# A change to a kernel

A Trainium2 kernel in raw Bass. Each change is traced through the code before it is run; then its result is given, and at the end why.

## The inputs

The reference program's inputs, by name, type and shape:

~~~text
x: float32 [50000, 128]
src: int32 [25000]
dst: int32 [25000]
L0_gnn_W1: float32 [128, 256]
L0_gnn_b1: float32 [256]
L0_gnn_W2: float32 [256, 128]
L0_gnn_b2: float32 [128]
L1_gnn_W_msg: float32 [128, 128]
L1_gnn_b_msg: float32 [128]
L1_gnn_W_att: float32 [256, 1]
L1_gnn_b_att: float32 [1]
L1_gnn_W_ih: float32 [384, 128]
L1_gnn_b_ih: float32 [384]
L1_gnn_W_hh: float32 [384, 128]
L1_gnn_b_hh: float32 [384]
L1_gnn_gamma: float32 [128]
L1_gnn_beta: float32 [128]
~~~

## The kernel

This version passes the check below. Parts that the changes do not touch are left out, as marked.

~~~python
from contextlib import ExitStack
import concourse.bass as bass
import numpy as np
from concourse import mybir
N = 50000
E = 25000
D = 128
P = 128
J = 4
GN = J * P
NG = -(-N // GN)
NP = NG * GN
NT = NG * J
TAIL = N - (NG - 1) * GN
U = 4
KEPT = 58
FREE = NG - KEPT
# ... lines 18 to 33 left out
GATES_OF_SLOT = [len(range(first, LATE + 2, 4)) for first in (4, 2)]
GATES = sum(GATES_OF_SLOT)
# ... lines 36 to 50 left out
class Mode:
# ... lines 52 to 55 left out
    def gathered(self, n, g):
        per_group = 16 * self.landings
        return g.dma(4, self.landings) + per_group * n * groups_of_slot(g.slot(4), 4)
# ... lines 59 to 63 left out
class Group:
    def __init__(self, i, c, kept=None, unroll=U):
        self.i, self.c, self.unroll = i, c, unroll
        self.index = i * unroll + c
        self.fixed = isinstance(i, int)
        self.kept = self.index >= FREE if self.fixed else kept
    def slot(self, k):
        return self.c % k
# ... lines 72 to 75 left out
    def pair(self):
        return self.i * (self.unroll // 2) + self.c // 2
    def gate_early(self):
        return self.c % 2 == 0 and not (self.fixed and not 2 <= self.index < LATE + 2)
# ... lines 80 to 89 left out
    def dma(self, k, n=1):
        return self.i * (16 * n * (self.unroll // k)) + 16 * n * (self.c // k + 1)
    def dma_freed(self, k, n=1):
        return self.i * (16 * n * (self.unroll // k)) + 16 * n * (self.c // k)
class Turn(Group):
    def __init__(self, i, c):
        super().__init__(i, c, unroll=8)
        self.turn = self.index
    def quads(self):
        return self.i * 2 + (self.c // 4 + 1)
    def quads_freed(self):
        return self.i * 2 + (self.c // 4 - 1)
    def half(self):
        return self.c // 4 % 2
    def closes(self):
        return self.c % 4 == 3 or self.fixed and self.turn == NG - 1
    def by_dve(self):
        return self.c % 8 == 7 or self.fixed and self.turn >= SHARED_FROM and self.c % 2 == 1
    def written_by_dve(self):
        if self.fixed:
            return sum(turn_at(t).by_dve() for t in range(self.turn + 1))
        return self.i + (self.c // 8 + 1)
    def written_by_act(self):
        if self.fixed:
            return self.turn + 1 - self.written_by_dve()
        return self.i * 7 + (self.c // 8 * 7 + self.c % 8 + 1)
    def in_quad(self):
        return [Turn(self.i, self.c - back) for back in range(self.c % 4, -1, -1)]
    def before(self):
        return Turn(self.i, self.c - 8)
def turn_at(turn):
    return Turn(*divmod(turn, 8))
SHARED_FROM = NG - 8
Y_FIRST = 6
PAIRS_READ = FREE // 2
PAIRS_ALL = NG // 2
def last_stage_pairs():
    read, held = 0, 0
    for q in range(PAIRS_ALL):
        if ((2 * q + 1) * PAIRS_READ + PAIRS_ALL) // (2 * PAIRS_ALL) > read:
            yield read, read
            read += 1
        else:
# ... lines 133 to 138 stand in the diff
    for u, sem in enumerate(slots):
        eng.wait_ge(sem, 16 * n * len(range(u, groups, len(slots))))
def wait(eng, sem, value):
    if isinstance(value, int) and value <= 0:
        return
    eng.wait_ge(sem, value)
def in_register(eng, value):
    return value if isinstance(value, int) else eng.to_reg(value)
def run_pass(eng, step, lag, kept_only=False, unroll=U):
    def at(i, u, kept=None):
        def group_of(stage_lag):
            g = Group(i, u - stage_lag, kept, unroll)
            return None if g.fixed and not (FREE if kept_only else 0) <= g.index < NG else g
        return group_of
    first, border, last = -(-(lag + unroll) // unroll), FREE // unroll, NG // unroll
    if not kept_only:
        for t in range(first * unroll):
            step(at(t // unroll, t % unroll))
        with eng.Fori(first, border) as i:
            for u in range(unroll):
                step(at(i, u, False))
    for t in range(border * unroll, (border + first) * unroll):
        step(at(t // unroll, t % unroll))
    with eng.Fori(border + first, last) as i:
        for u in range(unroll):
# ... lines 164 to 183 stand in the diff
        def sb(name, shape, dt=F32):
            return ctx.enter_context(nc.sbuf_tensor(name, shape, dt))
        def sem(name):
            return ctx.enter_context(nc.semaphore(name))
        def sems(name, k):
            return [sem(f"{name}{u}") for u in range(k)]
        XP = nc.dram_tensor("XP", [NG // 2, P, 2, J * D], F32).ap()
        G2 = nc.dram_tensor("G2", [NG // 2, P, 2, J * D], F32).ap()
        MT = nc.dram_tensor("MT", [NG // 2, P, 2, J * DM], F32).ap()
        SUM = nc.dram_tensor("SUM", [NG // 2, P, 2, J * D], F32).ap()
        SUMM = nc.dram_tensor("SUMM", [NG // 2, P, 2, J * DM], F32).ap()
        OWN = nc.dram_tensor("OWN", [NG, P, J * D], F32).ap()
        YT = nc.dram_tensor("YT", [NG // 2, P, 2, GN], F32).ap()
        HT = nc.dram_tensor("HT", [FREE // 2, P, 2, GN], F32).ap()
        HN = nc.dram_tensor("HN", [FREE, P, GN], F32).ap()
        HR = nc.dram_tensor("HR", [NG, P, GN], F32).ap()
# ... lines 200 to 210 left out
        def half_of_pair(table, g):
            return table[bass.ds(g.pair(), 1), :, g.c % 2:g.c % 2 + 1, :].rearrange("a p b n -> (a p) (b n)")
        def pair_of_table(table, pair):
            return table[pair:pair + 1].rearrange("a p b n -> (a p) (b n)")
        def row_of_group(table, g):
            return table[bass.ds(g.index, 1)].rearrange("a j p -> a (j p)").to_broadcast([P, GN])
        bank = [ctx.enter_context(nc.psum_tensor(f"bank{b}", [P, 512], F32)) for b in range(8)]
# ... lines 218 to 220 left out
        after = sb("after", [P, P])
        iota_b = sb("iota_b", [P, BACK + WIDE])
        part_n = sb("part_n", [P, 1])
        w12_sb = sb("w12_sb", [P, GN])
        w1_sb = w12_sb[:, 0:2 * P]
        w2_sb = w12_sb[:, 2 * P:GN].rearrange("p (h d) -> p h d", h=2)
# ... lines 227 to 270 left out
        bn = sb("bn", [P, 8])
# ... lines 272 to 278 left out
        keep = sb("keep", [P, KEPT * GN])
        def kept(g, at=0, n=GN):
            return keep[:, bass.ds((g.index - FREE) * GN + at, n)]
# ... lines 282 to 330 left out
        page_of = [J * DM if 2 <= u < 10 else GN for u in range(28)]
        page_at = [sum(page_of[:u]) for u in range(28)]
        room = sb("room", [P, sum(page_of)])
        pages = [room[:, at:at + n] for at, n in zip(page_at, page_of)][::-1]
        def pairs_from(page, n):
            return [room[:, page_at[page] + 2 * k * GN:page_at[page] + 2 * (k + 1) * GN] for k in range(n)]
        def halves(rows):
            return [pair[:, u * GN:(u + 1) * GN] for pair in rows for u in range(2)]
        def names(*counts):
            left = iter(pages)
            return [[next(left)[:, 0:GN] for _ in range(n)] for n in counts]
        s_pair = pairs_from(24, 2) + pairs_from(22, 1) + pairs_from(20, 1) + pairs_from(4, 1)
        a_x, a_xb, a_t, a_T, a_h0, a_h1, a_g, a_r, a_xt, a_dq = names(4, 4, 2, 2, 2, 2, 4, 4, 2, 2)
        n_r, n_z, n_T, n_h = names(4, 4, 4, 4)
        n_m = pages[18:26]
        n_gr = [page[:, 0:GN] for page in pages[16:18]]
        AD_ALL = DSQ
        c_y, c_ad, c_h, c_hn, c_a, c_r, c_z, c_t, (c_sq,) = names(4, 4, 4, 4, 2, 2, 2, 2, 1)
# ... lines 349 to 356 stand in the diff
        oh_ready = sem("oh_ready")
        oh_used = sem("oh_used")
        steps_ready = sem("steps_ready")
        deg_plus = sem("deg_plus")
        rooted = sem("rooted")
        coarse = sem("coarse")
        c_rows = sem("c_rows")
        starts_sb = sem("starts_sb")
        windows = sem("windows")
        windows_f = sem("windows_f")
        windows_T = sem("windows_T")
        held_steps = sem("held_steps")
        run_steps = sem("run_steps")
# ... lines 370 to 375 left out
        x_in, s_st = sems("x_in", 4), sems("s_st", 4) + sems("sst_oiny", 4)
        s_done, s_half, kept_in = sem("s_done"), sem("s_half"), sem("kept_in")
        landed = sems("landed", 4)
        a_st = sems("a_st", 4)
        a_oh, a_agg, a_xbs, a_own, a_trc, a_hid, a_relu, a_out, a_gs, a_rs = (
            sem("a_" + k) for k in "oh agg xb own trc hid relu out g r".split())
        a_xin, dq_st = sems("a_xin", 2), sem("dq_st")
        own_st = sems("own_st_in", 4)
        n_in, n_yst, n_mst = own_st, sems("n_yst", 4), sems("mst_ost", 8)
        n_oh, n_agg, n_zz, n_s6, n_sd, n_dq, n_var, n_root, n_rs, n_yy, n_tr, n_trc, n_mm, n_mc, n_adt, n_ad, n_hn, n_hk = (
            sem("n_" + k) for k in "oh agg zz s6 sd dq var root rs yy tr trc mm mc adt ad hn hk".split())
        h_st, ad_st = sems("h_st", 4), sem("ad_st")
        c_iny, c_ina, h_in = sems("c_iny", 4), sems("c_ina", 4), sems("h_in", 4)
        c_sgs, c_oh, c_agg, c_aT, c_pr, c_pz, c_pi, c_rs, c_zs, c_t1, c_t2, c_ns, c_ds, c_zd, c_hh, c_sqs = (
            sem("c_" + k) for k in "sg oh agg aT pr pz pi rs zs t1 t2 ns d zd hh sqs".split())
# ... lines 391 to 397 stand in the diff
        W_LOADS = 15
        CONSTS = 15
        ROUND = 16 * FREE // 4
        HELD = FREE // 2
        ALL = NG // 2
        s_in = x_in + [ad_st]
        X_ROUND = 16 * HELD // 5
        def scaled_stored(k):
            return 16 * len(range(k, ALL, 5)) if k < 5 else 0
        def wait_scaled_stored(eng):
            for k in range(5):
                eng.wait_ge(s_st[k], scaled_stored(k))
        def wait_written(eng, g):
            if g.by_dve():
                wait(eng, o_dve, g.written_by_dve() + NG)
            else:
                wait(eng, o_oo, g.written_by_act())
# ... lines 415 to 420 stand in the diff
            flag = sp.value_load(slow_i[0:1, 0:1], min_val=0, max_val=1)
            with sp.If(flag > 0):
                stored()
                sp.wait_ge(gen["tables"], 2 + 4 * (n + 1))
                with sp.Fori(0, ALL) as q:
                    for half in range(2):
                        sp.dma_start(table[bass.ds(q, 1), :, half:half + 1, :].rearrange("a p b n -> (a p) (b n)"), zeros[:, 0:J * width])\
                          .then_inc(gen["clear"], 16)
            stored()
        def general_pool(pool, n, rows, sums, width):
            q = gen
            flag = pool.value_load(slow_i[0:1, 0:1], min_val=0, max_val=1)
            with pool.If(flag > 0):
                pool.wait_ge(q["clear"], 16 * NG * (n + 1))
                last_row = pool.to_reg(NP - 1)
                with pool.Fori(0, ET) as t:
# ... lines 437 to 451 left out
        def general_act(act):
            q = gen
            with act.Fori(0, ET) as t:
                act.wait_ge(q["msg"], t + 1)
                nc.scalar.activation(e_att[:, 1:2], e_att[:, 0:1], ACT.Sigmoid).then_inc(q["att"], 1)
        def general_tensor(pe, n, width):
            q = gen
            with pe.Fori(0, ET) as t:
# ... lines 460 to 463 left out
        def general_vector(dve, n, width):
# ... lines 465 to 469 left out
            with dve.Fori(0, ET) as t:
# ... lines 471 to 503 left out
        def _(sp):
# ... lines 505 to 517 left out
            def load_pair(q):
                sp.dma_start(s_pair[q % 5], pair_of_table(x, q)).then_inc(s_in[q % 5], 16)
            for q in range(3):
                load_pair(q)
            for q in range(HELD, ALL):
                sp.dma_start(keep[:, (2 * q - FREE) * GN:(2 * q + 2 - FREE) * GN], pair_of_table(x, q)).then_inc(kept_in, 16)
# ... lines 524 to 527 left out
            for q in range(ALL + 3):
# ... lines 529 to 531 left out
                if q >= 3:
# ... lines 533 to 536 left out
                    sp.dma_start(pair_of_table(XP, done), s_pair[done % 5]).then_inc(s_st[done % 5], 16)
# ... lines 538 to 540 left out
            def conv(group_of):
# ... lines 542 to 546 left out
                if (g := group_of(0)) and not g.kept:
                    k = g.slot(4)
                    wait(sp, a_xbs, g.index if g.fixed and g.index < 4 else g.freed(4))
                    sp.dma_start(a_x[k], half_of_pair(x, g)).then_inc(x_in[k], 16)
# ... lines 551 to 561 left out
            def norm(group_of):
                if g := group_of(0):
                    k = g.slot(4)
                    wait(sp, n_zz, g.freed(4))
                    if g.fixed and g.index < 4:
                        wait(sp, n_agg, g.index)
                    sp.dma_start(n_r[k], group_of_table(OWN, g)).then_inc(n_in[k], 16)
                if g := group_of(6):
                    k = g.slot(4)
                    wait(sp, n_trc, g.done())
                    sp.dma_start(half_of_pair(YT, g), n_T[k]).then_inc(n_yst[k], 16)
                if g := group_of(8):
                    k = g.slot(8)
                    wait(sp, n_mc, g.done())
                    sp.dma_start(half_of_pair(MT, g), n_m[k][:]).then_inc(n_mst[k], 16)
                    if not g.kept:
                        wait(sp, n_hk, g.done())
                        sp.dma_start(group_of_table(HN, g), n_h[g.slot(4)]).then_inc(h_st[g.slot(4)], 16)
                    if g.gate_early() and not (g.fixed and g.index >= LATE):
                        gate_store(g)
            def gate_store(g):
                wait(sp, gr_copied, NG + g.gate())
# ... lines 584 to 586 left out
            for k in range(2):
                sp.wait_ge(n_yst[k], 16)
                sp.dma_start(c_y[k], half_of_pair(YT, Group(0, k))).then_inc(c_iny[k], 16)
# ... lines 590 to 593 left out
            sp.dma_start(ad_rows[whole * P:NT, :], n_h[3][0:AD_CHUNKS[-1], whole * P:GN]).then_inc(ad_st, 16)
            def stored():
# ... lines 596 to 598 left out
                wait_all_dmas(sp, n_mst)
                sp.wait_ge(ad_st, X_ROUND + 32)
                wait_all_dmas(sp, h_st, 1, FREE)
            gate_store(Group(LATE // 8, LATE % 8, unroll=8))
            sp.wait_ge(n_yy, NG)
            sp.wait_ge(ad_st, X_ROUND + 32)
            for k in range(4):
                sp.dma_start(c_ad[k], AD[k:k + 1].rearrange("a j p -> a (j p)").to_broadcast([P, GN])).then_inc(c_ina[k], 16)
            general_clear(sp, 2, SUMM, DM, stored)
            def gru(group_of):
                if g := group_of(0):
                    k = g.slot(4)
                    if not (g.fixed and g.index < 4):
                        wait(sp, c_sgs, g.freed(4))
                        sp.dma_start(c_ad[k], row_of_group(AD, g)).then_inc(c_ina[k], 16)
                    if g.gate_early():
                        wait(sp, gr_copied, NG + GATES + g.gate() - 2)
                        sp.dma_start(c_gr[g.gate_slot()], group_of_table(HR, g)).then_inc(gr_moved[g.gate_slot()], 16)
                if g := group_of(2):
                    k = g.slot(4)
                    wait(sp, c_ds, g.freed(4))
                    wait(sp, c_pz, g.freed(4))
                    if not (g.fixed and g.index < 2):
                        sp.dma_start(c_y[k], half_of_pair(YT, g)).then_inc(c_iny[k], 16)
                    if not g.kept:
                        wait(sp, c_t1, g.freed(4))
                        sp.dma_start(c_hn[k], group_of_table(HN, g)).then_inc(h_in[k], 16)
                if (g := group_of(7)) and not g.kept:
                    k = g.slot(4)
                    wait(sp, c_hh, g.done())
                    sp.dma_start(half_of_pair(HT, g), c_h[k]).then_inc(h_st[k], 16)
# ... lines 630 to 654 stand in the diff
            nc.gpsimd.iota(col_h[:], [[1, NT], [0, 2]], base=0, channel_multiplier=0, **exact).then_inc(consts, 1)
            nc.gpsimd.iota(col_s[:], [[1, NT + 1]], base=-1, channel_multiplier=0, **exact).then_inc(consts, 1)
            nc.gpsimd.iota(bound_c[:, 0:1], [[0, 1]], base=FAST_COLS[0][0], channel_multiplier=GN, **exact).then_inc(consts, 1)
            nc.gpsimd.iota(bound_c[:, 1:2], [[0, 1]], base=FAST_COLS[1][0], channel_multiplier=GN, **exact).then_inc(consts, 1)
            nc.gpsimd.iota(bound_c[:, 2:3], [[0, 1]], base=FAST_COLS[2][0], channel_multiplier=GN, **exact).then_inc(consts, 1)
            nc.gpsimd.iota(bound_r[:, 0, :], [[GN, NG]], base=FAST_COLS[0][0], channel_multiplier=0, **exact).then_inc(consts, 1)
            nc.gpsimd.iota(bound_r[:, 1, :], [[GN, NG]], base=FAST_COLS[1][0], channel_multiplier=0, **exact).then_inc(consts, 1)
            nc.gpsimd.iota(bound_r[:, 2, :], [[GN, NG]], base=FAST_COLS[2][0], channel_multiplier=0, **exact).then_inc(consts, 1)
            nc.gpsimd.memset(ones[:], 1.0).then_inc(consts, 1)
            nc.gpsimd.iota(iota_b[:], [[1, BACK + WIDE]], base=-BACK, channel_multiplier=0, **exact).then_inc(consts, 1)
            nc.gpsimd.iota(part_n[:], [[0, 1]], base=0, channel_multiplier=1, **exact).then_inc(consts, 1)
            nc.gpsimd.memset(win_one[:], 1.0).then_inc(consts, 1)
            for w, (at, n) in enumerate(FAST_COLS):
                last = nc.gpsimd.memset(inside_c[:, w:w + 1], float(n))
# ... lines 669 to 715 left out
            def norm_rows_stored():
                wait_all_dmas(pool, n_yst)
                wait_all_dmas(pool, n_mst)
                pool.wait_ge(n_agg, NG)
            pool.wait_ge(ready, 1)
            pool.wait_ge(dinv_ready, 5)
            for part, rows in enumerate(AD_CHUNKS):
                nc.gpsimd.dma_start(dq_rows[part * P:part * P + rows, :], spare[3][0:rows, part * P:(part + 1) * P]).then_inc(dq_st, 16)
            pool.wait_ge(dq_st, 16 * len(AD_CHUNKS))
            gathers(0, xp_rows, SUM, sum_rows, D, a_agg, scaled_rows_stored)
            gathers(1, g2_rows, SUM, sum_rows, D, n_agg, conv_rows_stored)
            gathers(2, mt_rows, SUMM, summ_rows, DM, c_agg, norm_rows_stored)
            pool.wait_ge(bn_ok, 2)
# ... lines 729 to 741 stand in the diff
            act.wait_ge(oh_ready, 1)
            for n in range(BATCHES):
                slot = n % OH_SLOTS
                wait(act, oh_used, n + 1 - OH_SLOTS)
                for c in range(2 * STEPPED):
                    at = 2 * (n * PAIRS + PAIRS - STEPPED) + c
                    last = nc.scalar.activation(step_hi[:, slot, c, 0:NT + 1], col_s[:], ACT.Sign, bias=hi_s[:, at:at + 1])
                last.then_inc(steps_ready, 1)
            nc.scalar.activation(p_q[0][:, 0:1], eps_sb[:, 0:1], ACT.Sqrt)
            act.wait_ge(w_loaded, 16 * W_LOADS)
            act.wait_ge(deg_plus, 1)
            nc.scalar.activation(root[:, 0:FIRST_COLS], deg[:, 0:FIRST_COLS], ACT.Sqrt).then_inc(rooted, 1)
            act.wait_ge(dinv_ready, 1)
            for q in range(ALL):
# ... lines 756 to 761 left out
                for half in range(2):
# ... lines 763 to 770 left out
                    for j in range(3 if q >= HELD else 0, J):
                        to = s_pair[q % 5][:, (half * J + j) * D:(half * J + j + 1) * D]
                        at = ((index - FREE) * J + j) * D
                        last = nc.scalar.activation(to, keep[:, at:at + D] if q >= HELD else to,
# ... lines 775 to 799 left out
            def norm(group_of):
                g = group_of(7)
                if g and not (g.fixed and g.index >= LATE):
# ... lines 803 to 807 left out
                if (g := group_of(3)) and not (g.fixed and g.index >= OWN_ROWS):
                    k = g.slot(4)
                    wait(act, n_rs, g.done())
                    wait(act, n_mst[g.slot(8)], g.dma_freed(8))
                    for j in range(J):
                        last = nc.scalar.activation(n_m[g.slot(8)][:, j * DM:j * DM + D], n_z[k][:, j * D:(j + 1) * D], ACT.Identity,
# ... lines 814 to 821 left out
            def hidden(g):
                k = g.slot(4)
                wait(act, n_hn, g.done())
                if not g.kept:
                    wait(act, h_st[k], g.dma_freed(4))
                nc.scalar.activation(kept(g) if g.kept else n_h[k], bank[6 + g.gate_slot()][:], ACT.Copy).then_inc(n_hk, 1)
                if g.gate_early() and not (g.fixed and g.index >= LATE):
                    reset_gate(g)
            def reset_gate(g):
# ... lines 831 to 833 left out
                nc.scalar.activation(n_gr[k], bank[7 - k][:], ACT.Copy).then_inc(gr_copied, 1)
            def norm_end():
                late = [Group(index // 8, index % 8, unroll=8) for index in range(LATE, NG)]
                hidden(late[0])
                wait_all_dmas(act, h_st, 1, FREE)
# ... lines 839 to 845 left out
                wait_all_dmas(act, n_mst)
                wait_all_dmas(act, h_st, 1, FREE)
                for k in range(2):
                    act.wait_ge(gr_moved[k], rows_stored(k) + 16 * GATES_OF_SLOT[k])
            def gru(group_of, mode):
                if g := group_of(4):
                    k = g.slot(2)
                    wait(act, c_pz, g.done())
# ... lines 854 to 859 left out
                if g := group_of(2):
                    k = g.slot(2)
                    wait(act, c_agg, g.done())
                    wait(act, c_pz, g.freed(2))
                    nc.scalar.activation(c_a[k], bank[k][:], ACT.Copy).then_inc(c_aT, 1)
                if g := group_of(3):
                    k = g.slot(2)
                    wait(act, c_pr, g.done())
                    wait(act, c_hh, g.freed(2))
                    nc.scalar.activation(c_r[k], bank_r[k][:], ACT.Sigmoid, bias=brz_sb[:, 0:1]).then_inc(c_rs, 1)
                if g := group_of(0):
                    k = g.slot(4)
                    wait(act, c_ina[k], g.dma(4))
                    wait(act, landed[k], mode.gathered(2, g))
                    wait(act, c_oh, g.freed(2))
# ... lines 875 to 878 left out
                if (g := group_of(2)) and g.gate_early():
                    k = g.gate_slot()
                    wait(act, gr_moved[k], rows_stored(k) + 16 * GATES_OF_SLOT[k] + g.gate_dma())
                    nc.scalar.activation(bank_r[0][:], c_gr[k], ACT.Copy).then_inc(gr_copied, 1)
                if g := group_of(5):
                    k = g.slot(4)
                    if g.fixed and g.index == NG - 1:
                        nc.scalar.activation(p_q[0][:, 0:1], eps_sb[:, 0:1], ACT.Sqrt)
                    wait(act, c_hh, g.done())
                    wait(act, c_sqs, g.done() - 1)
                    n = TAIL if g.fixed and g.index == NG - 1 else GN
                    nc.scalar.activation(c_sq[:, 0:n], kept(g, 0, n) if g.kept else c_h[k], ACT.Square,
                                         accum_out=hsq[:, bass.ds(g.index, 1)]).then_inc(c_sqs, 1)
            def batch_root():
                act.wait_ge(bn_v, 1)
                nc.scalar.activation(bn[:, 3:4], bn[:, 2:3], ACT.Sqrt, bias=eps_sb[:, 1:2]).then_inc(bn_r, 1)
                act.wait_ge(c_hh, NG)
                wait_all_dmas(act, h_st, 2, FREE)
            def final(turn_of):
                if (g := turn_of(0)) and g.closes():
                    k = g.half()
                    wait(act, o_var, g.quads())
                    nc.scalar.activation(p_q[k][:], p_v[k][:], ACT.Sqrt, bias=eps_sb[:, 0:1], scale=1.0 / D).then_inc(o_root, 1)
# ... lines 902 to 911 stand in the diff
                run_pass(act, conv, 4)
                conv_stored()
                run_pass(act, norm, 6, unroll=8)
                norm_end()
# ... lines 916 to 922 stand in the diff
                run_pass(act, norm, 6, unroll=8)
# ... lines 924 to 930 stand in the diff
            def link(ins):
                count[0] += 1
                ins.then_inc(dchain, 1)
                dve.wait_ge(dchain, count[0])
            nc.vector.memset(batt_sb[:, 1:2], 0.0)
            nc.vector.memset(eps_sb[:, 0:1], LN_EPS)
            link(nc.vector.memset(eps_sb[:, 1:2], BN_EPS))
            dve.wait_ge(loaded, 32)
            nc.vector.tensor_scalar(hi_i[:], dst_e[:], 7, None, ALU.logical_shift_right)
            link(nc.vector.tensor_scalar(lo_i[:], dst_e[:], P - 1, None, ALU.bitwise_and))
            nc.vector.tensor_scalar(hi_s[:], hi_i[:], -1.0, 0.5, ALU.mult, ALU.add).then_inc(oh_ready, 1)
            nc.vector.tensor_copy(hi_f.rearrange("p n b -> p (n b)"), hi_i[:])
            link(nc.vector.tensor_copy(lo_f.rearrange("p n b -> p (n b)"), lo_i[:]))
# ... lines 944 to 1000 left out
            def in_one_row(t, first, last):
                return t[q].rearrange("p w e -> p (w e)")[:, first:last]
# ... lines 1003 to 1056 left out
            for q in range(HELD, ALL):
                dve.wait_ge(s_st[q % 5], 16 * (q // 5))
                for half in range(2):
                    for j in range(3):
                        at = ((2 * q + half - FREE) * J + j) * D
                        column = (2 * q + half) * J + j
                        last = nc.vector.tensor_scalar(s_pair[q % 5][:, (half * J + j) * D:(half * J + j + 1) * D], keep[:, at:at + D],
# ... lines 1064 to 1076 left out
            def conv(group_of, mode):
# ... lines 1078 to 1089 left out
                if g := group_of(1):
                    k = g.slot(2)
                    wait(dve, a_xin[k], g.dma(2, 2))
# ... lines 1093 to 1104 left out
                if g := group_of(1):
                    k = g.slot(4)
                    if not g.kept:
                        wait(dve, x_in[k], g.dma(4) + X_ROUND)
                    wait(dve, a_rs, g.freed(4))
                    nc.vector.tensor_tensor(by_tile(a_xb[k]), by_tile(kept(g) if g.kept else a_x[k]), row_b2, ALU.add).then_inc(a_xbs, 1)
# ... lines 1111 to 1113 left out
            def norm(group_of, mode):
                if g := group_of(2):
                    k = g.slot(4)
                    wait(dve, n_in[k], g.dma(4) + 16 * groups_of_slot(k, 4))
# ... lines 1118 to 1132 left out
                if (g := group_of(3)) and g.fixed and g.index >= OWN_ROWS:
                    k = g.slot(4)
                    wait(dve, n_rs, g.done())
                    wait(dve, n_mst[g.slot(8)], g.dma_freed(8))
# ... lines 1137 to 1142 left out
                if g is None or g.fixed and g.index >= NG - 7:
                    g = group_of(8)
                    if g and g.fixed and g.index < NG - 7:
# ... lines 1146 to 1181 left out
            def norm_stored():
                wait_all_dmas(dve, n_yst)
                wait_all_dmas(dve, n_mst)
                wait_all_dmas(dve, h_st, 1, FREE)
                dve.wait_ge(n_hk, NG)
            def gru(group_of, mode):
                if g := group_of(1):
# ... lines 1189 to 1194 left out
                    last.then_inc(c_oh, 1)
                if g := group_of(3):
                    k = g.slot(2)
                    wait(dve, c_rs, g.done())
                    if not g.kept:
                        wait(dve, h_in[g.slot(4)], g.dma(4))
                    nc.vector.scalar_tensor_tensor(c_t[k], kept(g) if g.kept else c_hn[g.slot(4)], bhh_sb[:, 2:3], c_r[k],
                                                   ALU.add, ALU.mult).then_inc(c_t1, 1)
                    wait(dve, c_t1, g.done())
                    wait(dve, c_pi, g.done())
                    nc.vector.tensor_tensor(c_t[k], c_t[k], bank_n[k][:], ALU.add).then_inc(c_t2, 1)
                if g := group_of(4):
                    k = g.slot(2)
                    n = TAIL if g.fixed and g.index == NG - 1 else GN
# ... lines 1209 to 1215 left out
                    if not g.kept:
                        wait(dve, h_st[g.slot(4)], g.dma_freed(4) + ROUND)
                        wait(dve, c_sqs, g.freed(4))
                    h = kept(g, 0, n) if g.kept else c_h[g.slot(4)]
                    nc.vector.scalar_tensor_tensor(h, d, 1.0, t, ALU.mult, ALU.add,
                                                   accum_out=hsum[:, bass.ds(g.index, 1)]).then_inc(c_hh, 1)
                    if n < GN:
                        nc.vector.memset(kept(g, n, GN - n), 0.0)
            def batch_map():
                dve.wait_ge(c_sqs, NG)
                dve.wait_ge(c_hh, NG)
                nc.vector.tensor_reduce(bn[:, 0:1], hsum[:], AX_X, ALU.add)
                link(nc.vector.tensor_reduce(bn[:, 1:2], hsq[:], AX_X, ALU.add))
                link(nc.vector.scalar_tensor_tensor(bn[:, 4:5], bn[:, 0:1], -1.0 / N, bn[:, 0:1], ALU.mult, ALU.mult))
                link(nc.vector.tensor_tensor(bn[:, 4:5], bn[:, 4:5], bn[:, 1:2], ALU.add))
                nc.vector.tensor_scalar(bn[:, 2:3], bn[:, 4:5], 0.0, 1.0 / N, ALU.max, ALU.mult).then_inc(bn_v, 1)
                nc.vector.tensor_scalar(bn[:, 7:8], bn[:, 0:1], -1.0 / N, None, ALU.mult)
                dve.wait_ge(bn_r, 1)
                link(nc.vector.reciprocal(bn[:, 4:5], bn[:, 3:4]))
                link(nc.vector.tensor_tensor(bn[:, 5:6], gb_sb[:, 0:1], bn[:, 4:5], ALU.mult))
                nc.vector.scalar_tensor_tensor(bn[:, 6:7], bn[:, 5:6], bn[:, 7:8], gb_sb[:, 1:2], ALU.mult, ALU.add).then_inc(bn_ok, 1)
                wait_all_dmas(dve, h_st, 2, FREE)
            def final(turn_of):
                if g := turn_of(2):
                    wait(dve, o_tr, g.done())
# ... lines 1241 to 1244 left out
                if (m := turn_of(3)) and m.closes():
                    k = m.half()
                    wait(dve, o_s6, m.done())
                    for turn in Turn(m.i, m.c // 4 * 4 + 3).in_quad()[2:]:
                        wait_bank_written(dve, turn)
# ... lines 1250 to 1252 left out
                    nc.vector.tensor_tensor(p_v[k][:], part[2], part[5], ALU.add)
                    wait(dve, o_sd, m.i * 4 + (m.c // 4 * 2 + 1))
                    nc.vector.tensor_tensor(p_d[k][:], p_d[k][:], p_d[k][:], ALU.mult).then_inc(o_sd, 1)
                    wait(dve, o_sd, m.i * 4 + (m.c // 4 * 2 + 2))
                    nc.vector.scalar_tensor_tensor(p_v[k][:], p_d[k][:], D / 4.0, p_v[k][:], ALU.mult, ALU.add).then_inc(o_var, 1)
                if (e := turn_of(4)) and e.closes():
                    k = e.half()
                    wait(dve, o_root, e.quads())
                    nc.vector.reciprocal(p_r[k][:], p_q[k][:]).then_inc(o_dq, 1)
                    wait(dve, o_dq, e.quads())
                    nc.vector.scalar_tensor_tensor(p_m[k][:], p_s[k][:], -0.5, p_r[k][:], ALU.mult, ALU.mult).then_inc(o_rs, 1)
                    by_dve = [turn for turn in e.in_quad() if turn.by_dve()]
                    if by_dve:
# ... lines 1266 to 1275 stand in the diff
            with dve.If(flag > 0):
                general_tables()
                general_vector(dve, 0, D)
                wait_scaled_stored(dve)
                run_pass(dve, lambda group_of: conv(group_of, SLOW), 5)
                general_vector(dve, 1, D)
                conv_stored()
                run_pass(dve, lambda group_of: norm(group_of, SLOW), 8, unroll=8)
                general_vector(dve, 2, DM)
# ... lines 1285 to 1291 stand in the diff
                run_pass(dve, lambda group_of: conv(group_of, FAST), 5)
                conv_stored()
                run_pass(dve, lambda group_of: norm(group_of, FAST), 8, unroll=8)
# ... lines 1295 to 1301 stand in the diff
            pe.wait_ge(consts, CONSTS)
            for w in range(W):
                last = nc.tensor.matmul(bank[1][0:NG, w:w + 1], ended[:, w, :], ones[:, 0:1], start=True, stop=True)
            last.then_inc(coarse, 1)
            for n in range(BATCHES + 1):
                slot = n % OH_SLOTS
                pairs, tested = (PAIRS, PAIRS - STEPPED) if n < BATCHES else (REST, REST)
                pe.wait_ge(oh_ready, n + 2)
                for b in range(tested):
                    for c in range(2):
                        last = nc.tensor.matmul(bank[0][:, 0:NT], oh_lo[:, slot, b, :, c], oh_hi[:, slot, b, :, c],
                                                start=n == 0 and b + c == 0, stop=n == BATCHES and b == pairs - 1 and c == 1,
                                                skip_group_check=True)
# ... lines 1315 to 1351 left out
            def conv(group_of, mode):
                if g := group_of(1):
# ... lines 1354 to 1361 left out
                    if g.fixed and g.index == 0:
# ... lines 1363 to 1383 left out
            def recurrent(g):
                if g.c % 2:
                    wait(pe, n_hk, g.freed(1))
                else:
                    wait(pe, gr_copied, NG + min(g.gate() - 1, GATES) if g.fixed else NG + g.gate() - 1)
                nc.tensor.matmul(bank[6 + g.gate_slot()][:], whh_sb[:, 2 * D:3 * D], n_T[g.slot(4)], start=True, stop=True).then_inc(n_hn, 1)
                if g.gate_early() and not (g.fixed and g.index >= LATE):
# ... lines 1391 to 1394 left out
            def norm(group_of, mode):
                if g := group_of(0):
# ... lines 1397 to 1400 left out
                    for j, parts in enumerate(mode.parts):
                        for i, (w, at) in enumerate(parts):
                            first = w * mode.wide + at
                            last = nc.tensor.matmul(bank[k][:, j * D:(j + 1) * D], onehot[k][:, first:first + P],
# ... lines 1405 to 1407 left out
                if g and g.fixed and g.index >= NG - 3:
# ... lines 1409 to 1422 left out
            def products(g):
                y = n_T[g.slot(4)]
                wait(pe, n_trc, g.done())
                if not (g.fixed and g.index >= LATE):
# ... lines 1427 to 1442 left out
            def gru(group_of, mode):
                g = group_of(0)
                if g and g.fixed and g.index == 0 and mode is FAST:
# ... lines 1446 to 1450 left out
                if g := group_of(3):
                    k = g.slot(2)
                    y, a = c_y[g.slot(4)], c_a[k]
                    early_part = mode is FAST and g.fixed and g.index < 2
                    wait(pe, c_iny[g.slot(4)], g.dma(4))
                    if g.gate_early():
                        wait(pe, gr_copied, NG + GATES + g.gate())
# ... lines 1458 to 1468 left out
                    nc.tensor.matmul(bank_z[k][:], wc_sb[:, D:2 * D], a, start=False, stop=True).then_inc(c_pz, 1)
                if g := group_of(1):
                    k = g.slot(2)
                    wait(pe, c_aT, g.freed(2))
                    wait(pe, c_oh, g.done())
                    wait(pe, landed[g.slot(4)], mode.gathered(2, g))
                    for w, (at, n) in enumerate(mode.cols):
                        last = nc.tensor.matmul(bank[k][:, at:at + n], gath[g.slot(4)][:, w, 0:D], onehot[k][:, at:at + n],
                                                start=True, stop=True)
                    last.then_inc(c_agg, 1)
                    if g.fixed and g.index == 0:
                        busy(4, 7, 3 * D)
            def gru_end():
# ... lines 1482 to 1488 stand in the diff
                    tile = slice(j * P, (j + 1) * P)
                    last = nc.tensor.matmul(out_bank[:, tile], rows[:, tile], ident[:], is_transpose=True,
                                            start=first and j == 0, stop=not first and j == J - 1, skip_group_check=True)
                return last
            def final(turn_of):
# ... lines 1494 to 1503 stand in the diff
                general_tensor(pe, 0, D)
                run_pass(pe, lambda group_of: conv(group_of, SLOW), 3)
                pe.wait_ge(a_gs, NG)
                general_tensor(pe, 1, D)
                run_pass(pe, lambda group_of: norm(group_of, SLOW), 6, unroll=8)
                norm_end()
                pe.wait_ge(n_hk, NG)
# ... lines 1511 to 1517 stand in the diff
                pe.wait_ge(a_gs, NG)
                run_pass(pe, lambda group_of: norm(group_of, FAST), 6, unroll=8)
                norm_end()
# ... lines 1521 to 1527 stand in the diff
    from concourse.bass_utils import run_bass_kernel_spmd
    a = {k.split("gnn_")[-1]: np.asarray(v) for k, v in inputs.items()}
    x = np.zeros((NP, D), a["x"].dtype)
    x[:N] = a["x"]
    xT = np.ascontiguousarray(x.reshape(NG, GN, D).transpose(0, 2, 1))
    x = np.ascontiguousarray(x.reshape(NG // 2, 2, J, P, D).transpose(0, 3, 1, 2, 4)).reshape(NG // 2, P, 2, J * D)
    src, dst = np.zeros(EL, a["src"].dtype), np.full(EL, PAD_DST, a["dst"].dtype)
    src[:E], dst[:E] = a["src"], a["dst"]
    def columns(v):
        return np.ascontiguousarray(v.reshape(-1, P).T)
    arrays = {
        "x": x, "xT": xT, "src": src, "dst": dst, "W1": a["W1"], "b1": columns(a["b1"]), "W2": a["W2"], "b2": a["b2"],
        "W_msg": a["W_msg"], "b_msg": a["b_msg"], "W_att": a["W_att"], "b_att": a["b_att"],
# ... lines 1541 to 1551 left out
~~~

## The check

Each version is built for the chip and then run in the instruction-level simulator with its race detector on. The run must end, and the outputs must be finite and agree with the reference within bounds. A version can fail by a data race, a semaphore race, a deadlock, NaN or inf, wrong values, a read of memory that it has not written, or a refusal by the build. The simulator fills memory that was never written with NaN and refuses most reads of bytes that still belong to an earlier tile.

## Change 1, to the kernel above

~~~diff
--- before.py
+++ after.py
@@ -133,6 +133,8 @@
             yield PAIRS_READ + held, None
             held += 1
 LAST_PAIRS = list(last_stage_pairs())
+Y_SLOTS = 6
+H_SLOTS = 4
 def groups_of_slot(u, k):
     return len(range(u, NG, k))
 def wait_all_dmas(eng, slots, n=1, groups=NG):
@@ -164,20 +166,13 @@
             step(at(i, u, True))
     for t in range(last * unroll, NG + lag):
         step(at(t // unroll, t % unroll))
-def run_turns(eng, step, lag):
-    def at(i, u):
+def run_turns(step, lag):
+    def at(turn):
         def turn_of(stage_lag):
-            t = Turn(i, u - stage_lag) if not isinstance(i, int) else turn_at(i * 8 + u - stage_lag)
-            return None if t.fixed and not 0 <= t.turn < NG else t
+            return turn_at(turn - stage_lag) if 0 <= turn - stage_lag < NG else None
         return turn_of
-    first, last = -(-(lag + 8) // 8), NG // 8 - 1
-    for t in range(first * 8):
-        step(at(t // 8, t % 8))
-    with eng.Fori(first, last) as i:
-        for u in range(8):
-            step(at(i, u))
-    for t in range(last * 8, NG + lag):
-        step(at(t // 8, t % 8))
+    for turn in range(NG + lag):
+        step(at(turn))
 def build_gnn(nc, x, xT, src, dst, w1, b1, w2, b2, wmsg, bmsg, watt, batt, wih, bih, whh, bhh, gamma, beta, out):
     ctx = ExitStack()
     with ctx:
@@ -349,8 +344,13 @@
         c_sg = pages[25:27]
         c_gr = (pages[27][:, 0:GN], w12_sb[:])
         (o_t,) = names(4)
-        o_ys, o_hs, o_os = pairs_from(12, 2) + pairs_from(20, 2), pairs_from(16, 2), pairs_from(4, 4)
-        o_y, o_h, o_o = halves(o_ys), halves(o_hs), halves(o_os)
+        o_ys, o_hs = pairs_from(12, 2) + pairs_from(20, 2) + pairs_from(8, 2), pairs_from(16, 2) + pairs_from(4, 2)
+        o_y = halves(o_ys)
+        def states_of_pair(q):
+            pair, read = LAST_PAIRS[q]
+            return keep[:, (2 * pair - FREE) * GN:(2 * pair - FREE + 2) * GN] if read is None else o_hs[read % H_SLOTS]
+        def state_of_turn(turn):
+            return states_of_pair(turn // 2)[:, turn % 2 * GN:(turn % 2 + 1) * GN]
         loaded = sem("loaded")
         w_loaded = sem("w_loaded")
         consts = sem("consts")
@@ -391,7 +391,7 @@
         n_gp, gr_copied, gr_moved = a_agg, a_gs, a_st[0:2]
         bn_v, bn_r, bn_ok = sem("bn_v"), sem("bn_r"), sem("bn_ok")
         o_dve = a_trc
-        o_iny, o_st = sems("o_iny", 4), n_mst[0:4]
+        o_iny, o_st, o_kept_st = sems("o_iny", 4), n_mst[0:4], n_mst[4:8]
         o_q, o_tr, o_s6, o_sd, o_dq, o_var, o_root, o_rs, o_oo = (sem("o_" + k) for k in "q tr s6 sd dq var root rs oo".split())
         def rows_stored(k):
             return 16 * groups_of_slot(k, 4)
@@ -415,6 +415,14 @@
         def wait_bank_written(eng, g):
             if not (g.fixed and g.turn < 8):
                 wait_written(eng, g.before())
+        y_in = o_iny + x_in[0:2]
+        def y_landed(q):
+            before = 0 if q % Y_SLOTS < 4 else X_ROUND + ROUND
+            return before + 16 * (q // Y_SLOTS + 1)
+        def h_landed(read):
+            return ROUND + 16 * (read // H_SLOTS + 1)
+        def read_stored(read):
+            return messages_stored(read % H_SLOTS) + 16 * (read // H_SLOTS + 1)
         def messages_stored(k):
             return 16 * len(range(k, NG, 8))
         def general_clear(sp, n, table, width, stored):
@@ -630,25 +638,33 @@
             run_pass(sp, gru, 7)
             wait_all_dmas(sp, h_st, 2, FREE)
             sp.wait_ge(c_sqs, FREE)
-            for q in range(PAIRS_ALL + 7):
+            for q in range(PAIRS_ALL + 9):
                 if q < PAIRS_ALL:
                     pair, read = LAST_PAIRS[q]
                     if q == 2:
                         sp.wait_ge(c_sgs, NG)
-                    if q >= 4:
-                        sp.wait_ge(o_tr, 2 * (q - 4) + 2)
+                    if q == 4:
+                        sp.wait_ge(c_t1, NG)
+                        sp.wait_ge(c_pz, NG)
+                    if q >= Y_SLOTS:
+                        sp.wait_ge(o_tr, 2 * (q - Y_SLOTS) + 2)
+                    sp.dma_start(o_ys[q % Y_SLOTS], pair_of_table(YT, pair)).then_inc(y_in[q % Y_SLOTS], 16)
                     if read is not None:
-                        if read >= 2:
-                            sp.wait_ge(o_tr, 2 * LAST_PAIRS.index((read - 2, read - 2)) + 2)
-                        sp.dma_start(o_hs[read % 2], pair_of_table(HT, pair)).then_inc(h_in[read % 2], 16)
-                    sp.dma_start(o_ys[q % 4], pair_of_table(YT, pair)).then_inc(o_iny[q % 4], 16)
-                if q >= 7:
-                    done = q - 7
+                        if read == 2:
+                            sp.wait_ge(c_hh, NG)
+                        if read >= H_SLOTS:
+                            sp.wait_ge(o_st[read % H_SLOTS], read_stored(read - H_SLOTS))
+                        sp.dma_start(o_hs[read % H_SLOTS], pair_of_table(HT, pair)).then_inc(h_in[read % H_SLOTS], 16)
+                if q >= 9:
+                    done = q - 9
                     for turn in (2 * done, 2 * done + 1):
                         wait_written(sp, turn_at(turn))
-                    sp.dma_start(pair_of_table(out, LAST_PAIRS[done][0]), o_os[done % 4]).then_inc(o_st[done % 4], 16)
+                    pair, read = LAST_PAIRS[done]
+                    sp.dma_start(pair_of_table(out, pair), states_of_pair(done))\
+                      .then_inc(o_kept_st[pair % 4] if read is None else o_st[read % H_SLOTS], 16)
             for k in range(4):
-                sp.wait_ge(o_st[k], messages_stored(k) + 16 * len(range(k, PAIRS_ALL, 4)))
+                sp.wait_ge(o_st[k], messages_stored(k) + 16 * len(range(k, PAIRS_READ, 4)))
+                sp.wait_ge(o_kept_st[k], messages_stored(4 + k) + 16 * len([pair for pair in range(PAIRS_READ, PAIRS_ALL) if pair % 4 == k]))
         @block.gpsimd
         def _(pool):
             exact = dict(allow_small_or_imprecise_dtypes=True)
@@ -729,13 +745,10 @@
             for turn in range(NG):
                 g = turn_at(turn)
                 pair, read = LAST_PAIRS[turn // 2]
-                if read is None:
-                    h = kept(turn_at(2 * pair + turn % 2))
-                else:
-                    h = o_h[read % 2 * 2 + turn % 2]
-                    pool.wait_ge(h_in[read % 2], ROUND + 16 * (read // 2 + 1))
+                if read is not None:
+                    pool.wait_ge(h_in[read % H_SLOTS], h_landed(read))
                 wait(pool, o_tr, g.freed(4))
-                nc.gpsimd.tensor_scalar(o_t[g.slot(4)], h, bn[:, 5:6], bn[:, 6:7], ALU.mult, ALU.add).then_inc(o_q, 1)
+                nc.gpsimd.tensor_scalar(o_t[g.slot(4)], state_of_turn(turn), bn[:, 5:6], bn[:, 6:7], ALU.mult, ALU.add).then_inc(o_q, 1)
         @block.scalar
         def _(act):
             act.wait_ge(consts, 2)
@@ -902,10 +915,9 @@
                 if (g := turn_of(4)) and not g.by_dve():
                     k = g.slot(8)
                     wait(act, o_rs, g.quads())
-                    wait(act, o_st[k // 2], g.dma_freed(8) + messages_stored(k // 2))
                     for j in range(J):
                         m = g.slot(4) * J + j
-                        last = nc.scalar.activation(o_o[k][:, j * D:(j + 1) * D], bank[k][:, j * D:(j + 1) * D], ACT.Identity,
+                        last = nc.scalar.activation(state_of_turn(g.turn)[:, j * D:(j + 1) * D], bank[k][:, j * D:(j + 1) * D], ACT.Identity,
                                                     bias=p_m[k // 4][:, m:m + 1], scale=p_r[k // 4][:, m:m + 1])
                     last.then_inc(o_oo, 1)
             with act.If(flag > 0):
@@ -916,7 +928,7 @@
                 general_act(act)
                 run_pass(act, lambda group_of: gru(group_of, SLOW), 5)
                 batch_root()
-                run_turns(act, final, 4)
+                run_turns(final, 4)
             with act.If(flag < 1):
                 run_pass(act, conv, 4)
                 conv_stored()
@@ -924,7 +936,7 @@
                 norm_end()
                 run_pass(act, lambda group_of: gru(group_of, FAST), 5)
                 batch_root()
-                run_turns(act, final, 4)
+                run_turns(final, 4)
         @block.vector
         def _(dve):
             count = [0]
@@ -1266,10 +1278,9 @@
                         wait(dve, o_rs, e.quads())
                     for turn in by_dve:
                         u = turn.slot(8)
-                        wait(dve, o_st[u // 2], turn.dma_freed(8) + messages_stored(u // 2))
                         for j in range(J):
                             n = turn.slot(4) * J + j
-                            last = nc.vector.tensor_scalar(o_o[u][:, j * D:(j + 1) * D], bank[u][:, j * D:(j + 1) * D],
+                            last = nc.vector.tensor_scalar(state_of_turn(turn.turn)[:, j * D:(j + 1) * D], bank[u][:, j * D:(j + 1) * D],
                                                            p_r[k][:, n:n + 1], p_m[k][:, n:n + 1], ALU.mult, ALU.add)
                         last.then_inc(o_dve, 1)
             chained = count[0]
@@ -1285,7 +1296,7 @@
                 norm_stored()
                 run_pass(dve, lambda group_of: gru(group_of, SLOW), 4)
                 batch_map()
-                run_turns(dve, final, 4)
+                run_turns(final, 4)
             count[0] = chained
             with dve.If(flag < 1):
                 wait_scaled_stored(dve)
@@ -1295,7 +1306,7 @@
                 norm_stored()
                 run_pass(dve, lambda group_of: gru(group_of, FAST), 4)
                 batch_map()
-                run_turns(dve, final, 4)
+                run_turns(final, 4)
         @block.tensor
         def _(pe):
             pe.wait_ge(coarse, 1)
@@ -1482,7 +1493,7 @@
                 for gates in (c_aT, c_rs, c_t1, c_t2, c_zs):
                     pe.wait_ge(gates, NG)
                 for turn in range(Y_FIRST):
-                    pe.wait_ge(o_iny[turn // 2], 16)
+                    pe.wait_ge(y_in[turn // 2], y_landed(turn // 2))
                     turned(bank[turn], o_y[turn], True)
             def turned(out_bank, rows, first):
                 for j in range(J):
@@ -1494,10 +1505,10 @@
                 if g := turn_of(1):
                     k = g.slot(8)
                     out_bank = bank[k]
-                    wait(pe, o_iny[k // 2], g.dma(8))
+                    pe.wait_ge(y_in[g.turn // 2 % Y_SLOTS], y_landed(g.turn // 2))
                     wait_bank_written(pe, g)
                     if not (g.fixed and g.turn < Y_FIRST):
-                        turned(out_bank, o_y[k], True)
+                        turned(out_bank, o_y[g.turn % (2 * Y_SLOTS)], True)
                     wait(pe, o_q, g.done())
                     turned(out_bank, o_t[g.slot(4)], False).then_inc(o_tr, 1)
             with pe.If(flag > 0):
@@ -1511,7 +1522,7 @@
                 general_tensor(pe, 2, DM)
                 run_pass(pe, lambda group_of: gru(group_of, SLOW), 3)
                 gru_end()
-                run_turns(pe, final, 1)
+                run_turns(final, 1)
             with pe.If(flag < 1):
                 conv_begin()
                 run_pass(pe, lambda group_of: conv(group_of, FAST), 3)
@@ -1521,7 +1532,7 @@
                 pe.wait_ge(n_hk, NG)
                 run_pass(pe, lambda group_of: gru(group_of, FAST), 3)
                 gru_end()
-                run_turns(pe, final, 1)
+                run_turns(final, 1)
 _INS = ["x", "xT", "src", "dst", "W1", "b1", "W2", "b2", "W_msg", "b_msg", "W_att", "b_att", "W_ih", "b_ih", "W_hh", "b_hh", "gamma", "beta"]
 def kernel(**inputs):
     import concourse.bacc as bacc
~~~

### Trace

1. Hunks in order.
- `Y_SLOTS = 6` and `H_SLOTS = 4` are new.
- `run_turns` loses its `Fori` and unrolls all turns.
- `o_ys` grows to six pairs and `o_hs` to four. `o_os` goes, and outputs land in place through `states_of_pair` and `state_of_turn`.
- `o_kept_st = n_mst[4:8]` is new beside `o_st = n_mst[0:4]`.
- `y_in`, `y_landed`, `h_landed` and `read_stored` are added.
- The SP tail loop gets new waits, a changed load order, and a store lag of 9 instead of 7.
- Pool, ScalarE and VectorE use the in-place state and drop their `o_st` waits.
- PE uses `y_in` and `o_y[g.turn % (2 * Y_SLOTS)]`.

2. Constants. GN = 512, NG = 98, FREE = 40, PAIRS_READ = 20, PAIRS_ALL = 49, ROUND = 160, X_ROUND = 64. `messages_stored(k)` is 13 × 16 = 208 for k = 0 and 1, and 12 × 16 = 192 for k = 2 to 7.

3. Unrolled turns: do the fixed branches agree with the increments? For fixed turns `written_by_dve` counts directly and `written_by_act` is turn + 1 minus that. `turn_at` gives integer `i`, and `None` is returned outside 0 to 97. PE, ScalarE and VectorE all receive the same turns. This agrees.

4. Room space. `pages` runs backwards, so `c_y` is room pages 27 to 24, `c_ad` 23 to 20, `c_h` 19 to 16, `c_hn` 15 to 12, `c_a` 11 and 10, `c_r` 9 and 8, `c_z` 7 and 6, `c_t` 5 and 4. `pairs_from(8, 2)` needs 2048 words; the old four pairs from page 4 already lay in pages 4 to 11. With message pages at least 512 words wide, the new y pairs stay in pages 8 to 11 and the new state pairs in 4 to 7. `o_t` is 27 to 24. No new pair overlaps another.

5. Load counts. `y_in[4]` is `x_in[0]`: the scaling loads give 4 × 16 = 64, conv gives 10 × 16 = 160, so `X_ROUND + ROUND` = 224 is the right base. `h_in[k]` has 10 × 16 = 160 after the GRU, so `h_landed(0)` = 176 is right. For y slot reuse at q = 6, `o_tr >= 2` follows turns 0 and 1, whose y transposes PE issued before the state transposes. The Trainium skill's TensorE page says matmuls start and complete in program order, so this holds.

6. In-place output: may the write pass Pool's read? Pool reads `state_of_turn(turn)` and increments `o_q`; PE waits `o_q` and increments `o_tr`; VectorE waits `o_tr` and works through to `o_rs`; the writers wait `o_rs`. The read is over. The Square reads of `keep` are covered by `dve.wait_ge(c_sqs, NG)` ahead of `bn_ok`, and on ScalarE by its own earlier place in the chain. The store follows `wait_written(sp, turn_at(turn))`. ScalarE and VectorE read PSUM and write SBUF, which is legal.

7. First use of `o_ys[4]` at q = 4, over `c_r` and `c_a`. The waits are `c_t1 >= 98` and `c_pz >= 98`. The last PE read of `c_a` carries `c_pz`, so that half is ordered. `c_r` is read by the operation that increments `c_t1`. However, ScalarE refills `c_r[k]` only after `wait(act, c_hh, g.freed(2))`, which hints that `c_r` lives until `c_hh`, perhaps as `d`. The lines that place `d` (1209 to 1215) are left out, so a race here is possible but not shown.

8. First use of `o_hs[2]` and `o_hs[3]`, over `c_t` and `c_z`: `if read == 2: sp.wait_ge(c_hh, NG)` comes before. The final GRU operation of each group reads `t` and carries `c_hh`, so all gates are finished. It closes.

9. Reuse of state slots: is each awaited store issued ahead of its wait on the SP queue? The generator gives a read at q when (40q + 69) // 98 exceeds the reads so far.
- q = 0: 69 // 98 = 0, kept. q = 1: 109 gives 1, read 0. q = 2 and 3: 149 and 189 give 1, kept. q = 4: 229 gives 2, read 1.
- q = 6: 309 gives 3, read 2. q = 9: 429 gives 4, read 3. q = 11: 509 gives 5, read 4. q = 12: 549 gives 5, kept. q = 13: 589 gives 6, read 5.

10. Read 4 at q = 11 waits for read 0's store. Read 0 is at position 1, and `done = q - 9` stores position 1 at q = 10. That store is already issued, so this one is satisfied.

11. Read 5 at q = 13. The line is `sp.wait_ge(o_st[read % H_SLOTS], read_stored(read - H_SLOTS))`, that is `o_st[1] >= read_stored(1)` = 208 + 16 = 224. `o_st[1]` is `n_mst[1]`, which stands at 208 after the 13 message stores of slot 1. The only further increments are the tail stores with `read % 4 == 1`; kept pairs go to `o_kept_st`. The first such store is for read 1, at position 4.

12. When is position 4 stored? `if q >= 9: done = q - 9` gives done = 4 at q = 13. That block stands after the `if q < PAIRS_ALL` block holding the wait. SP must therefore pass the wait at q = 13 before it can issue the store that would satisfy it. Could another engine issue it? ScalarE and VectorE issue no tail stores, and `s_st`, `h_st` and `y_in` are other semaphores. Nothing else raises `n_mst[1]`, so SP blocks for ever on its own later instruction.

13. Consequence for the others. SP has issued y pair 13 before the wait but no later y or state pair. Pool stops at turn 26, waiting `h_in[1]` for read 5; PE stops on `o_q`; ScalarE and VectorE follow. The distance is 10 for read 4 but 9 for read 5, and also 9 for read 7 (q = 18 against read 3 at q = 9), so it is no one-off.

14. Remaining places. The final totals fit: five reads per `o_st` slot, and kept pairs counted by `pair % 4` from 20 to 48. The `o_kept_st` base `messages_stored(4 + k)` = 192 is right. The PE index `g.turn % 12` matches pair slot `turn // 2 % 6`.

15. Weighing. The self-wait on `o_st[1]` at q = 13 is certain on every schedule and in both flag branches, since the SP tail is common. The `c_r` overlap at q = 4 would be met earlier, but it rests on unseen lines and remains only possible. The forecast is a hang: SP waits for a store that it issues only after the wait.

Verdict before the run: it deadlocks (chance of passing: 3 in 100).

### Result

The version failed with a data race.

~~~text
RaceCondition: Single-core race (core 0)
WRITE(room) without proper synchronization with prior op WRITE(room) which is DVE instruction #3833, but this WRITE is only synchronized with DVE instructions through #3831. The current op is SDMA packets on HWDGE queue of SP (qSPDynamicHW) engines 0,1,2,3,4,5,6,7,8,9,10,11,12,13,14,15 (#1258 on engine 0).
Prior Instruction I-22463 : DVE TensorScalarPtr wait:S[c_ns]>=97 out=[dt.float32@room_set+4664:[[14400, 128], [1, 512]]] in=[dt.float32@room_set+13888:[[14400, 128], [1, 512]], -1, dt.float32@room_set+2584:[[14400, 128], [1, 512]]] op0=AluOpType.add reverse0=False op1=AluOpType.subtract reverse1=False apply_transpose=False is_tensor_scalar_addr=False is_scalar_tensor_tensor=True is_tensor_tensor_scan=False negate_second_output=False  update:S[c_d]++1
Current Instruction I-2100 :  SP DMACopy wait:S[c_pz]>=98 out=[dt.float32@room_set+4144:[[14400, 128], [1, 1024]]] in=[dt.float32@YT_set+131072:[[1024, 128], [1, 1024]]] queue=qSPDynamicHW mode=Copy oob_is_err=True cce_op=AluOpType.bypass single_packet=False ant_dge_precooked=True  update:S[x_in0]+=16
~~~

## Trying a fix

Step 7 suspected this: DVE writes `d` at room+4664, `c_r[0]`, behind `c_ns` >= 97, inside the SP load of `o_ys[4]`, 4144 to 5168. `c_t1` comes too early; `c_hh` follows the last read of `d`. Steps 11 and 12 also hold, so the store lag becomes 8.

~~~diff
--- before.py
+++ after.py
@@ -639,5 +639,5 @@
             wait_all_dmas(sp, h_st, 2, FREE)
             sp.wait_ge(c_sqs, FREE)
-            for q in range(PAIRS_ALL + 9):
+            for q in range(PAIRS_ALL + 8):
                 if q < PAIRS_ALL:
                     pair, read = LAST_PAIRS[q]
@@ -645,5 +645,5 @@
                         sp.wait_ge(c_sgs, NG)
                     if q == 4:
-                        sp.wait_ge(c_t1, NG)
+                        sp.wait_ge(c_hh, NG)
                         sp.wait_ge(c_pz, NG)
                     if q >= Y_SLOTS:
@@ -656,6 +656,6 @@
                             sp.wait_ge(o_st[read % H_SLOTS], read_stored(read - H_SLOTS))
                         sp.dma_start(o_hs[read % H_SLOTS], pair_of_table(HT, pair)).then_inc(h_in[read % H_SLOTS], 16)
-                if q >= 9:
-                    done = q - 9
+                if q >= 8:
+                    done = q - 8
                     for turn in (2 * done, 2 * done + 1):
                         wait_written(sp, turn_at(turn))
~~~

`c_hh` at 98 follows every gate write and read in pages 8 and 9, and `c_pz` still covers `c_a`. The closest reuse of a state slot is 9 positions, so with lag 8 its store is issued one turn of the loop earlier. A store needs loads at most two positions further on, long issued. The range of 57 still stores position 48. The left-out lines of `final` remain the risk. Chance of passing: 88 in 100.

The patched version passed the check.

The pass bears out that waiting for `c_hh` before q = 4 and storing at lag 8 satisfy the check; it was not run on a chip. The try's bound of two positions is too low: ScalarE writes turn 3 in the step that first waits `o_var` for the quad of turn 7, and VectorE raises that only after it has waited `o_tr` for turn 8, so the store of position 1 needs the load of position 4. Three positions still leave room at lag 8. No run tested the lag hunk alone, and that `c_r` has no use beyond `c_hh` rests partly on left-out lines. The patch cures the race. It gives up letting y pairs 4 and 5 and state read 1 load during the last gate steps. `if read == 2` now waits for nothing new.

## Why change 1 failed

The rule is that `c_r[k]` is free only at `c_hh`, the count that `wait(act, c_hh, g.freed(2))` takes before ScalarE refills it. In VectorE's step, stage 3 raises `c_t1` for group 97 before stage 4 handles group 96, so the full count of `c_t1` orders nothing about that group's `d`. Before the change, pages 4 to 11 were `o_os`, written only after `act.wait_ge(c_hh, NG)` and `dve.wait_ge(c_hh, NG)`.

`o_ys[5]` starts at 5168 and so takes the last 8 words of `c_r[0]` as well; the wait at q = 4 also comes before that load.

A chip would be exposed too (not run): the Trainium skill's overview page calls unsynced access to the same memory a real hazard, and here either `d` or the loaded pair can be overwritten.

The trace in hindsight. Step 7 reached the right place and left it open: it noted that `c_r` "lives until `c_hh`, perhaps as `d`", then called the race not shown. It also placed `o_ys[4]` over `c_r` and `c_a`, but its 1024 words lie over `c_r` alone, and `c_a` lies under `o_ys[5]`. The lines that place `d` are not printed, but the guard on the refill of `c_r` was, and it is stronger than `sp.wait_ge(c_t1, NG)`. That gave good grounds to forecast the race. Step 15 ranked it below the hang, although q = 4 precedes q = 13.

Step 1 says that Pool drops an `o_st` wait, but the removed Pool lines hold only an `h_in` wait; the `o_st` waits were on ScalarE and VectorE. Steps 9 to 13 recount correctly: read 5 at q = 13 waits for the store of position 4, issued later in that trip. That hang follows from the code but was not run, since the race stopped the simulator first. In the patched version `done = q - 8` stores position 4 at q = 12, and the shortest distance between two reads of one state slot is 9.

To carry over. When a DMA queue takes over buffers that compute engines filled in an earlier phase, order the load after the last read and write of every page that it covers. The semaphore that a page's own refill waits on can show how long the page lives, as `c_hh` does for `c_r[k]`, and a count ordered after that one then serves too. Check whether the buffer was reused for a later result after the operation whose semaphore is awaited.
